# A change to a kernel

A Trainium2 kernel in raw Bass. Each change is traced through the code before it is run; then its result is given, and at the end why.

## The inputs

From the reference program:

~~~python
kernel_name = 'mk_rec_standalone_d1_rec_r8_b161b8'
~~~

The reference program's inputs, by name, type and shape:

~~~text
r_goby_idx: int32 [2048]
r_is_indel: int32 [2048]
r_matches_ref: int32 [2048]
r_from_seq: int32 [2048, 64]
r_to_seq: int32 [2048, 64]
r_count_fwd: int32 [2048]
r_count_rev: int32 [2048]
r_nwf_numbers: int32 [11, 2048, 32]
r_nwf_freqs: int32 [11, 2048, 32]
L0_rec_goby_emb: float32 [100, 4]
L0_rec_bool_emb: float32 [2, 2]
L0_rec_count_emb: float32 [12500, 5]
L0_rec_base_emb: float32 [85, 6]
L0_rec_seq_Wx: float32 [6, 256]
L0_rec_seq_Wh: float32 [64, 256]
L0_rec_seq_b: float32 [256]
L0_rec_nwf_num_emb: float32 [6, 1000, 4]
L0_rec_nwf_freq_emb: float32 [6, 1000, 4]
L0_rec_nwf_Wx: float32 [6, 8, 32]
L0_rec_nwf_Wh: float32 [6, 8, 32]
L0_rec_nwf_b: float32 [6, 32]
L0_rec_reduce_W: float32 [234, 64]
L0_rec_reduce_b: float32 [64]
~~~

## The kernel

This version passes the check below. Parts that the changes do not touch are left out, as marked.

~~~python
from contextlib import ExitStack
from itertools import zip_longest
import numpy as np
import concourse.bass as bass
from concourse import mybir
F32 = mybir.dt.float32
BF16 = mybir.dt.bfloat16
I32 = mybir.dt.int32
I16 = mybir.dt.int16
U8 = mybir.dt.uint8
ALU = mybir.AluOpType
ACT = mybir.ActivationFunctionType
P = 128
B = 2048
SLOTS = B // P
LANES = P
SEQ_T, NWF_T = 64, 32
TOK_ROWS = 96
SEQ_H, SEQ_E, VOCAB = 64, 6, 85
NWF_H, NWF_E, NWF_ROWS = 8, 8, 1000
FEATURES = 11
COLS = FEATURES * LANES
SETS = [(0, 2), (2, 2), (4, 2), (6, 2), (8, 1), (9, 2)]
NSETS = len(SETS)
# ... lines 25 to 36 stand in the diff
         ((1152, 256, ((5, 0, 256),)), (1024, 128, ((4, 0, 128),)))]
GATES = [(2, ACT.Tanh), (0, ACT.Sigmoid), (1, ACT.Sigmoid), (3, ACT.Sigmoid)]
FORGET = 2
PAIRS = []
for _m, (_f, _n) in enumerate(SETS):
    if _n == 2:
        PAIRS += [[(_ty, _m, (0, 1)), (_ty, _m, (2, 3))] for _ty in range(2)]
    else:
        PAIRS.append([(_ty, _m, (0, 1, 2, 3)) for _ty in range(2)])
NPAIRS = len(PAIRS)
ALL_PAIRS = NPAIRS * NWF_T
SET_LAST = [max(j for j, pair in enumerate(PAIRS) if pair[0][1] == m) for m in range(NSETS)]
SHARE = 2 * FEATURES * B // P
PAIRS_AT = [[] for _ in CELLS]
# ... lines 51 to 65 stand in the diff
    kind, step, k = CELLS[n]
# ... lines 67 to 72 stand in the diff
    _x = [("x", _r, _m) for _r, _m in SETS_AT[_n]]
    if CELLS[_n][0] == "seq":
        USES += [("gate", _n, 0), *_x, ("gate", _n, 1)]
        if later_seq(_n) is not None:
            USES.append(("sx", later_seq(_n)))
        USES.append(("gate", _n, 3))
    else:
# ... lines 80 to 96 stand in the diff
            return stack.enter_context(nc.sbuf_tensor(name, shape, dt))
        def sem(name):
            return ctx.enter_context(nc.semaphore(name))
# ... lines 100 to 106 stand in the diff
        seq_out_w = sb("seq_out_w", [P, OUT], F32)
        nwf_w = sb("nwf_w", [P, 2, NSETS, 4, 64], F32)
# ... lines 109 to 115 stand in the diff
        def gather_small(pool, places):
            for n, s in places:
                table = (goby_emb, bool_emb, bool_emb, count_emb, count_emb)[n]
                at, width = ((0, 4), (4, 2), (6, 2), (8, 5), (13, 5))[n]
                nc.gpsimd.indirect_dma_start(
# ... lines 121 to 128 stand in the diff
        seq_c = sb("seq_c", [P, 2, 2 * CH], F32)
        nwf_c = [sb(f"nwf_c{k}", [P, p[1] + q[1]], F32) for k, (p, q) in enumerate(PARTS)]
        nwf_x = sb("nwf_x", [P, 2, COLS], F32)
        seq_x = sb("seq_x", [P, X_RING, 2, CH], BF16)
        tok = sb("tok", [TOK_ROWS, 2, 4 * CH], BF16)
        seq_hot = sb("seq_hot", [TOK_ROWS, 2, 4 * CH], BF16)
        low = sb("low", [P, LOW_RING, 2, 4 * CH], BF16)
        high = sb("high", [P, HIGH_RING, 2, CH], U8)
        hot = sb("hot", [P, HOT_RING, 4, 2, CH], BF16)
        kept = sb("kept", [P, KEPT_RING, 2, CH], F32)
        gates = {g: sb(f"gate{g}", [P, 2, 2 * CH], F32) for g in (0, 1, 3)}
        ig = sb("ig", [P, 2 * CH], F32)
        tanh_c = sb("tanh_c", [P, 2 * CH], F32)
        raw = sb("raw", [P, 2, SHARE], I32)
        near = sb("near", [P, SHARE], I16)
        wrap = sb("wrap", [P, SHARE], I16)
        low_of = sb("low_of", [P, 2, SHARE], BF16)
        high_of = sb("high_of", [P, 2, SHARE], U8)
        W = SEQ_T * 2 * B // P
        tok_raw = gates[0][:, :, :].rearrange("p a c -> p (a c)").bitcast(I32)
        tok_near = gates[1][:, 0, :].bitcast(I16)
        tok_wrap = gates[1][:, 1, :].bitcast(I16)
        tok_of = gates[3][:, 0, :].bitcast(BF16)
        spare = kept[:, :, :, :].rearrange("p a b c -> p (a b c)")
        NT, XB = 2 * NSETS + 1, 4 * SEQ_H
        room = [0]
        def part_of(words):
            room[0] += words
            return spare[:, room[0] - words:room[0]]
        def by_table(flat):
            return flat.rearrange("p (n d) -> p n d", n=NT)
        tab_f, tab_r = by_table(part_of(NT * 32)), by_table(part_of(NT * 32))
# ... lines 161 to 173 stand in the diff
        s_few = sem("s_few")
        s_tokens = sem("s_tokens")
        s_cst = sem("s_cst")
        s_tables = sem("s_tables")
        s_x_w = sem("s_x_w")
        s_h_w = sem("s_h_w")
        s_rows = sem("s_rows")
        s_bias = sem("s_bias")
        s_late = sem("s_late")
        s_chain = sem("s_chain")
        s_few_idx = sem("s_few_idx")
        s_small_set = sem("s_small_set")
        tokens_made = sem("tokens_made")
        tokens_stored = sem("tokens_stored")
# ... lines 188 to 194 left out
        ab_done = sem("ab_done")
        f_ready = sem("f_ready")
        f_done = sem("f_done")
        low_here = [sem(f"low_here{n}") for n in range(LOW_RING)]
        high_here = [sem(f"high_here{n}") for n in range(HIGH_RING)]
        hot_ready = sem("hot_ready")
        looked_up = sem("looked_up")
        kept_ready = sem("kept_ready")
        ig_ready = sem("ig_ready")
        c_scaled = sem("c_scaled")
        c_ready = sem("c_ready")
        tanh_ready = sem("tanh_ready")
        h_ready = sem("h_ready")
# ... lines 208 to 215 stand in the diff
        def widths(n):
            kind, _, k = CELLS[n]
            return (CH, CH) if kind == "seq" else (PARTS[k][0][1], PARTS[k][1][1])
        def flat(bank):
            return bank[:, :, :].rearrange("p b c -> p (b c)")
        def in_sbuf(n):
            return slice(0, sum(widths(n)))
        def in_psum(n):
            wp, wq = widths(n)
            return slice(CH - wp, CH + wq)
        def h_of(n):
            kind, _, k = CELLS[n]
            return seq_h[:, k, :, :].rearrange("p b c -> p (b c)") if kind == "seq" else nwf_h[k][:, :]
        def c_of(n):
            kind, _, k = CELLS[n]
            return seq_c[:, k, :] if kind == "seq" else nwf_c[k][:, :]
        def begin_use(pe, what):
            at_least(pe, ab_done, USE[what] - 1)
            return ab[USE[what] % 2]
        def ab_is_done(eng, what):
            at_least(eng, ab_done, USE[what] + 1)
# ... lines 237 to 241 left out
        def in_range(dve, near, wrap, src, rows, to=None):
            link(dve, nc.vector.tensor_scalar(near, src, float(-rows), float(rows - 1), ALU.max, ALU.min))
            link(dve, nc.vector.tensor_scalar(wrap, near, 0.0, float(rows), ALU.is_lt, ALU.mult))
            return nc.vector.tensor_tensor(near if to is None else to, near, wrap, ALU.add)
        def make_few(dve):
# ... lines 247 to 253 stand in the diff
        def load_raw(sp, r):
            at_least(sp, digits_made, r - 1)
            sp.dma_start(raw[:, r % 2, :], indices[:, r, :]).then_inc(raw_here[r % 2], 16)
        def make_digits(dve, r):
            dve.wait_ge(raw_here[r % 2], 16 * (r // 2 + 1))
            link(dve, in_range(dve, near[:, :], wrap[:, :], raw[:, r % 2, :], NWF_ROWS))
            at_least(dve, digits_stored[r % 2], 32 * (r // 2))
            nc.vector.tensor_scalar(low_of[:, r % 2, :].bitcast(I16), near[:, :], 127, LOW_BITS,
                                    ALU.bitwise_and, ALU.bitwise_or)
            link(dve, nc.vector.tensor_scalar(wrap[:, :], near[:, :], 7, 7, ALU.logical_shift_right, ALU.bitwise_and))
            nc.vector.tensor_copy(high_of[:, r % 2, :], wrap[:, :]).then_inc(digits_made, 1)
        def store_digits(sp, r):
            sp.wait_ge(digits_made, r + 1)
            for to, of in ((low_dram, low_of), (high_dram, high_of)):
                sp.dma_start(to[r, :, :, :, :].rearrange("j g u c -> (j g u c)").rearrange("(p c) -> p c", p=P),
                             of[:, r % 2, :]).then_inc(digits_stored[r % 2], 16)
        def in_parts(dve, parts, left, rest):
            for part in range(3):
                link(dve, nc.vector.tensor_copy(parts(part), left))
                if part < 2:
                    link(dve, nc.vector.tensor_tensor(rest, left, parts(part), ALU.subtract))
                left, rest = rest, left
        def make_x_weights(dve):
            dve.wait_ge(s_cst, 16)
            dve.wait_ge(s_x_w, 16)
# ... lines 279 to 293 left out
        def load_tokens(sp, s):
            step, k = divmod(s, 2)
            at_least(sp, seq_hot_ready, s - 1)
            if s == 0:
                sp.wait_ge(tokens_stored, 16)
            sp.dma_start(tok[:, s % 2, :],
                         tok_dram[step:step + 1, 4 * k:4 * k + 4, :, :, :].rearrange("t h z o l -> t (h z o l)")
                         .to_broadcast([TOK_ROWS, 4 * CH])).then_inc(tok_here[s % 2], 16)
# ... lines 302 to 307 left out
        def seq_lookup(pe, s):
            at_least(pe, seq_hot_ready, s + 1)
            to = begin_use(pe, ("sx", s))
            view = seq_hot[:, s % 2, :].rearrange("p (q h z l) -> p q h z l", q=2, h=2, z=2)
            for q in range(2):
                for z in range(2):
                    for c in range(2):
                        last = nc.tensor.matmul(to[64 * z + 32 * c:64 * z + 32 * c + 32, q, :],
                                                seq_tab[0:TOK_ROWS, 32 * c:32 * c + 32], view[:, q, :, z, :],
                                                start=True, stop=True)
            last.then_inc(ab_ready, 1)
        def seq_store_x(act, s):
            act.wait_ge(ab_ready, USE["sx", s] + 1)
            nc.scalar.copy(seq_x[:, s % X_RING, :, :], ab[USE["sx", s] % 2][:, :, :]).then_inc(ab_done, 1)
        def load_pair(sp, p):
            step, j = divmod(p, NPAIRS)
            if j == 0:
                sp.wait_ge(digits_stored[step % 2], 32 * (step // 2 + 1))
            at_least(sp, hot_ready, p - LOW_RING + 1)
            sp.dma_start(low[:, p % LOW_RING, :, :],
                         low_dram[step:step + 1, j, :, :, :].rearrange("t (h g) u c -> t h (g u c)", h=2)
                         .to_broadcast([P, 2, 4 * CH])).then_inc(low_here[p % LOW_RING], 16)
            at_least(sp, kept_ready, p - HIGH_RING + 1)
            for g in range(4):
                sp.dma_start(high[32 * g:32 * g + 32, p % HIGH_RING, :, :].rearrange("p u c -> p (u c)"),
                             high_dram[step, j, g:g + 1, :, :].rearrange("g u c -> g (u c)")
                             .to_broadcast([32, 2 * CH])).then_inc(high_here[p % HIGH_RING], 16)
        def compare_pair(dve, p):
            at_least(dve, low_here[p % LOW_RING], 16 * (p // LOW_RING + 1))
            at_least(dve, looked_up, p - HOT_RING + 1)
            nc.vector.tensor_scalar(hot[:, p % HOT_RING, :, :, :].rearrange("p g u c -> p (g u c)"),
                                    low[:, p % LOW_RING, :, :].rearrange("p u c -> p (u c)"),
                                    cst[:, C_LOW:C_LOW + 1], None, ALU.is_equal).then_inc(hot_ready, 1)
        def look_up(pe, p):
            at_least(pe, hot_ready, p + 1)
            at_least(pe, kept_ready, p)
            for i, (ty, m, _) in enumerate(PAIRS[p % NPAIRS]):
                for part in range(3):
                    for g in range(4):
                        last = nc.tensor.matmul(e_ps[32 * g:32 * g + 32, i, :], tab[:, part, 2 * m + ty, :],
                                                hot[:, p % HOT_RING, g, i, :],
                                                start=(part == 0), stop=(part == 2))
            last.then_inc(looked_up, 1)
        def keep_wanted(dve, p):
            at_least(dve, high_here[p % HIGH_RING], 4 * 16 * (p // HIGH_RING + 1))
            at_least(dve, looked_up, p + 1)
            if p >= KEPT_RING:
                r, j = divmod(p - KEPT_RING, NPAIRS)
                dve.wait_ge(ab_ready, USE["x", r, PAIRS[j][0][1]] + 1)
            nc.vector.scalar_tensor_tensor(out=kept[:, p % KEPT_RING, :, :].rearrange("p u c -> p (u c)"),
# ... lines 358 to 360 left out
                                           op0=ALU.is_equal, op1=ALU.mult).then_inc(kept_ready, 1)
        def set_input(pe, r, m):
            first, last_pair = SET_LAST[m] - (SETS[m][1] == 2), SET_LAST[m]
            at_least(pe, kept_ready, NPAIRS * r + last_pair + 1)
            to = begin_use(pe, ("x", r, m))
# ... lines 366 to 368 left out
            for ty, k, q, p, i in units:
                last = nc.tensor.matmul(to[32 * q:32 * q + 32, 0, 0:n], cst[:, C_RED + 32 * ty:C_RED + 32 * ty + 32],
                                        kept[:, (NPAIRS * r + p) % KEPT_RING, i, k * n:(k + 1) * n],
                                        start=(ty == 0), stop=(ty == 1))
            last.then_inc(ab_ready, 1)
# ... lines 374 to 376 left out
        def store_x(act, r, m):
            f, count = SETS[m]
            what = ("x", r, m)
            act.wait_ge(ab_ready, USE[what] + 1)
            nc.scalar.copy(nwf_x[:, r % 2, f * LANES:(f + count) * LANES],
                           ab[USE[what] % 2][:, 0, 0:count * LANES]).then_inc(ab_done, 1)
# ... lines 383 to 385 left out
        def gate(pe, n, g):
            kind, step, k = CELLS[n]
            place = GATES[g][0]
            h = h_of(n)
            wp = widths(n)[0]
            if g == 0:
# ... lines 392 to 395 left out
                if step:
                    at_least(pe, h_ready, NUMBER[kind, step - 1, k] + 1)
                    if kind == "nwf":
                        pe.wait_ge(q_moved[k], 32 * step)
            if g == FORGET:
                at_least(pe, c_ready, n)
                bank = f_ps
            else:
                bank = begin_use(pe, ("gate", n, g))
            def tiles(lhs, rhs, spans, start, stop):
                for block, span in enumerate(spans):
                    if span is None:
                        continue
                    a, b = span
                    for half in range(2):
                        rows = slice(64 * half, 64 * half + 64)
                        to = 64 * (half ^ block)
                        cols = slice(CH - wp + a, CH - wp + b) if block == 0 else slice(CH + a, CH + b)
                        last = nc.tensor.matmul(flat(bank)[to:to + 64, cols], lhs(rows, half, block),
                                                rhs(rows, block, a, b), start=start, stop=stop)
                return last
            def h_rhs(rows, block, a, b):
                if kind == "nwf" and block:
                    return nwf_hq[k][rows, a:b]
                return h[rows, wp * block + a:wp * block + b]
# ... lines 421 to 438 stand in the diff
            wp = widths(n)[0]
            if kind == "seq":
                return [(block, CH * block, CH, None) for block in range(2)]
            return [(block, wp * block + a, c, nwf_bias[:, m, GATES[g][0]:GATES[g][0] + 1])
                    for block in range(2) for m, a, c in PARTS[k][block][2]]
        def at_h(to, of, parts, function):
            for block, a, c, bias in parts:
                for half in range(2):
                    rows = slice(64 * half, 64 * half + 64) if block else slice(0, P)
                    there = slice(64 - 64 * half, 128 - 64 * half) if block else rows
                    if block or not half:
                        last = nc.scalar.activation(to[rows, a:a + c], of[there, a:a + c], function,
                                                    bias=0.0 if bias is None else bias[there, :])
            return last
        def in_place(to, of, n, g):
            if CELLS[n][0] == "seq":
                return nc.scalar.activation(to, of, GATES[g][1])
            for _, a, c, bias in pieces(n, g):
                last = nc.scalar.activation(to[:, a:a + c], of[:, a:a + c], GATES[g][1], bias=bias)
            return last
        def activate(act, n, g):
            what = ("gate", n, g)
            act.wait_ge(ab_ready, USE[what] + 1)
            at_least(act, h_ready if g == 3 else ig_ready, n - 1)
            to, of = gates[g][:, n % 2, in_sbuf(n)], flat(ab[USE[what] % 2])[:, in_psum(n)]
            if g == 3 and CELLS[n][0] == "seq":
                last = at_h(to, of, pieces(n, g), GATES[g][1])
            else:
                last = in_place(to, of, n, g)
            last.then_inc(ab_done, 1)
# ... lines 469 to 472 left out
        def input_product(pool, n):
# ... lines 474 to 476 left out
            nc.gpsimd.tensor_tensor(ig[:, cols], gates[0][:, n % 2, cols], gates[1][:, n % 2, cols],
                                    ALU.mult).then_inc(ig_ready, 1)
        def scale_c(dve, n):
            if n == 0:
                dve.wait_ge(state_set, 1)
            dve.wait_ge(f_done, n + 1)
            f = flat(f_ps)[:, in_psum(n)]
            nc.vector.tensor_tensor(f, c_of(n), f, ALU.mult).then_inc(c_scaled, 1)
# ... lines 485 to 489 left out
        def tanh_of(act, n):
            wp, wq = widths(n)
            at_least(act, c_ready, n + 1)
            at_least(act, h_ready, n)
            if CELLS[n][0] == "seq":
                last = at_h(tanh_c[:, in_sbuf(n)], c_of(n), [(0, 0, wp, None), (1, wp, wq, None)], ACT.Tanh)
            else:
                last = nc.scalar.activation(tanh_c[:, in_sbuf(n)], c_of(n), ACT.Tanh)
            last.then_inc(tanh_ready, 1)
        def new_h(pool, n):
            cols = in_sbuf(n)
            at_least(pool, tanh_ready, n + 1)
            ab_is_done(pool, ("gate", n, 3))
            kind, step, k = CELLS[n]
            if kind == "nwf" and step:
# ... lines 505 to 512 stand in the diff
                .to_broadcast([P, NSETS * 4, 8, 8]), ALU.mult).then_inc(nwf_w_ready, 1)
        def move_q(sp, n):
            _, step, k = CELLS[n]
            wp, wq = widths(n)
            sp.wait_ge(h_ready, n + 1)
            for half in range(2):
                sp.dma_start(nwf_hq[k][64 * half:64 * half + 64, :], nwf_h[k][64 - 64 * half:128 - 64 * half, wp:wp + wq]
                             ).then_inc(q_moved[k], 16)
# ... lines 521 to 564 stand in the diff
                    if n >= 2 and CELLS[n - 2][0] == "nwf" and CELLS[n - 2][1] + 1 < NWF_T:
                        move_q(sp, n - 2)
                    if n - 1 in ROUND_AT:
# ... lines 568 to 580 stand in the diff
                                 y[:, 8 * z:8 * z + 8, :]).then_inc(y_stored, 16)
                sp.wait_ge(y_stored, 32)
# ... lines 583 to 594 stand in the diff
                    compare_pair(dve, p)
                for n in range(NCELLS):
                    if n:
                        add_c(dve, n - 1)
                    pairs = PAIRS_AT[n]
                    compared = [p + HOT_RING for p in pairs if p + HOT_RING < ALL_PAIRS]
                    for p in pairs[:1]:
                        keep_wanted(dve, p)
                    if later_seq(n) is not None:
# ... lines 604 to 657 stand in the diff
                for n in range(NCELLS):
                    is_seq = CELLS[n][0] == "seq"
                    if not is_seq:
                        store_sets(act, n)
                    activate(act, n, 0)
# ... lines 663 to 673 left out
                    if n == LAST_SEQ + 1:
                        act.wait_ge(ab_ready, USE[("small",)] + 1)
                        act.wait_ge(hot_ready, ALL_PAIRS)
                        nc.scalar.copy(small, ab[USE[("small",)] % 2][:, 0, :]).then_inc(ab_done, 1)
                tanh_of(act, LAST)
            @block.tensor
# ... lines 680 to 686 stand in the diff
                        pe.wait_ge(nwf_w_ready, 2)
                    pairs = PAIRS_AT[n]
                    if CELLS[n][0] == "seq":
                        gate(pe, n, 0)
                        for p in pairs[:1]:
# ... lines 692 to 705 left out
                    if n == LAST_SEQ + 1:
                        pe.wait_ge(s_gather, 16 * len(SMALL))
                        to = begin_use(pe, ("small",))
                        rows = small_rows[:, :, :].rearrange("b s d -> b (s d)")
                        for q in range(4):
# ... lines 711 to 729 stand in the diff
    p = np.arange(P)
    quarter, high, dim = p // 32, (p % 32) // 4, p % 4
    for ty in range(2):
        c[p, C_RED + 32 * ty + 8 * quarter + 4 * ty + dim] = 1.0
    c[:, C_DIAG:C_DIAG + 64] = (p[:, None] % 64) // 8 == np.arange(64)[None, :] // 8
# ... lines 735 to 740 stand in the diff
    return c
def laid_out(f):
    few = np.stack([f[k] for k in ("r_goby_idx", "r_is_indel", "r_matches_ref", "r_count_fwd", "r_count_rev")])
    seqs = np.stack([f["r_from_seq"], f["r_to_seq"]]).reshape(2, LANES, 2, 4, 2, SEQ_T)
    tokens = seqs.transpose(5, 2, 3, 0, 4, 1).reshape(P, SEQ_T * 2 * B // P)
    kinds = [f[k].reshape(FEATURES, LANES, 4, 4, NWF_T) for k in ("r_nwf_numbers", "r_nwf_freqs")]
    stream = np.empty((NWF_T, NPAIRS, 4, 2, CH), np.int32)
    for j, pair in enumerate(PAIRS):
        for u, (ty, m, quads) in enumerate(pair):
            first, count = SETS[m]
            unit = kinds[ty][first:first + count, :, quads[0]:quads[-1] + 1]
            stream[:, j, :, u, :] = unit.transpose(4, 3, 2, 0, 1).reshape(NWF_T, 4, CH)
    indices = stream.reshape(NWF_T, P, SHARE).transpose(1, 0, 2)
    tables = np.zeros((P, 2 * NSETS + 1, 32), np.float32)
    for ty, k in enumerate(("L0_rec_nwf_num_emb", "L0_rec_nwf_freq_emb")):
        for m in range(NSETS):
            for a in range(8):
                part = f[k][m, a * P:min((a + 1) * P, NWF_ROWS), :]
                tables[:part.shape[0], 2 * m + ty, 4 * a:4 * a + 4] = part
    tables[:VOCAB, 2 * NSETS, :SEQ_E] = f["L0_rec_base_emb"]
    seq_x_w = np.zeros((2, 64, 4 * SEQ_H), np.float32)
    seq_x_w[:, :X_ROWS, :] = np.tile(f["L0_rec_seq_Wx"], (9, 1))
    seq_x_w[:, X_ROWS:X_ROWS + 3, :] = f["L0_rec_seq_b"]
    seq_h_w = np.tile(f["L0_rec_seq_Wh"], (2, 1)).reshape(P, 4, SEQ_H)
    by_row = [np.tile(f[k].transpose(1, 0, 2).reshape(NWF_H, NSETS * 4, 8), (8, 1, 1))
              for k in ("L0_rec_nwf_Wh", "L0_rec_nwf_Wx")]
# ... lines 767 to 778 stand in the diff
    nc = bacc.Bacc("TRN2", target_bir_lowering=False, num_devices=1)
    arrays, args = {}, []
    for name, a in zip(_NAMES, laid_out({k: np.asarray(v) for k, v in inputs.items()})):
        a = np.ascontiguousarray(a)
        arrays[f"in_{name}"] = a
        args.append(nc.dram_tensor(f"in_{name}", a.shape, mybir.dt.from_np(a.dtype), kind="ExternalInput").ap())
    args.append(nc.dram_tensor("out_y", (B, OUT), F32, kind="ExternalOutput").ap())
# ... lines 786 to 788 left out
~~~

## The check

Each version is built for the chip and then run in the instruction-level simulator with its race detector on. The run must end, and the outputs must be finite and agree with the reference within bounds. A version can fail by a data race, a semaphore race, a deadlock, NaN or inf, wrong values, a read of memory that it has not written, or a refusal by the build. The simulator fills memory that was never written with NaN and refuses most reads of bytes that still belong to an earlier tile.

## Change 1, to the kernel above

~~~diff
--- before.py
+++ after.py
@@ -25,12 +25,12 @@
 OUT = 64
 CH = 512
 CELLS = []
-for _r in range(NWF_T + 1):
-    for _p in range(2):
-        if _r < NWF_T:
-            CELLS += [("seq", 2 * _r + _p, 0), ("seq", 2 * _r + _p, 1)]
-        if _r:
-            CELLS.append(("nwf", _r - 1, _p))
+for _r in range(NWF_T):
+    CELLS += [("seq", 2 * _r, 0), ("seq", 2 * _r, 1)]
+    if _r:
+        CELLS.append(("nwf", _r - 1, 1))
+    CELLS += [("seq", 2 * _r + 1, 0), ("seq", 2 * _r + 1, 1), ("nwf", _r, 0)]
+CELLS.append(("nwf", NWF_T - 1, 1))
 NCELLS = len(CELLS)
 NUMBER = {x: n for n, x in enumerate(CELLS)}
 PARTS = [((0, 512, ((0, 0, 256), (1, 256, 256))), (512, 512, ((2, 0, 256), (3, 256, 256)))),
@@ -51,15 +51,15 @@
 SETS_AT = [[] for _ in CELLS]
 for _r in range(NWF_T):
     _j = NPAIRS * _r
-    _share = [3, 3, 3, 2] if _r == 0 else [2, 2, 2, 2, 2, 1]
+    _share = [2, 2, 2, 2, 3] if _r == 0 else [2, 2, 1, 2, 2, 2]
     _first = NUMBER["seq", 2 * _r, 0]
     for _k, _n in enumerate(_share):
         PAIRS_AT[_first + _k] = list(range(_j, _j + _n))
         _j += _n
         SETS_AT[_first + _k + 1] += [(_r, m) for m in range(NSETS)
                                      if _j - _n <= NPAIRS * _r + SET_LAST[m] < _j]
-FIRST_ROUNDS = 2
-ROUND_AT = {(2 if _r == 2 else NUMBER["nwf", _r - 3, 1]): _r for _r in range(FIRST_ROUNDS, NWF_T)}
+FIRST_ROUNDS = 1
+ROUND_AT = {(0, 3)[_r - 1] if _r < 3 else NUMBER["nwf", _r - 3, 1]: _r for _r in range(FIRST_ROUNDS, NWF_T)}
 AHEAD, X_RING = 2, 3
 LOW_RING, HIGH_RING, HOT_RING, KEPT_RING = 4, 5, 2, 4
 def later_seq(n):
@@ -67,6 +67,7 @@
     s = 2 * step + k + AHEAD
     return s if kind == "seq" and s < 2 * SEQ_T else None
 LAST = NCELLS - 1
+FIRST_NWF = NUMBER["nwf", 0, 0]
 LAST_SEQ = NUMBER["seq", SEQ_T - 1, 1]
 USES = [("sx", _s) for _s in range(AHEAD)]
 for _n in range(NCELLS):
@@ -80,17 +81,16 @@
         USES += [*_x, ("gate", _n, 0), ("gate", _n, 1), ("gate", _n, 3)]
     if _n == LAST_SEQ + 1:
         USES.append(("small",))
+USES.append("dense")
 USE = {x: n for n, x in enumerate(USES)}
 LOW_BASE, LOW_BITS = 128.0, 0x4300
-SMALL_DIMS = 19
-REST = FEATURES * NWF_H + SMALL_DIMS
 X_ROWS = 9 * SEQ_E
-C_ID, C_RED, C_DIAG, C_LOW, C_HIGH, C_SEQ, C_XP, C_ALL = 0, 128, 192, 256, 257, 258, 259, 262
+C_ID, C_RED, C_DIAG, C_LOW, C_HIGH, C_SEQ, C_XP, C_SLOT, C_QUARTER, C_ALL = 0, 128, 192, 256, 257, 258, 259, 262, 266, 270
 def at_least(eng, sem, value):
     if value > 0:
         eng.wait_ge(sem, value)
 def build(nc, few, tokens, indices, goby_emb, bool_emb, count_emb, tables, seq_x_w, seq_h_w, rows, bias, rest_rows,
-          seq_rows, consts, out):
+          seq_rows, dense_rows, consts, out):
     ctx = ExitStack()
     with ctx:
         def sb(name, shape, dt, stack=ctx):
@@ -100,7 +100,6 @@
         low_dram = nc.dram_tensor("low_digits", [NWF_T, NPAIRS, 4, 2, CH], BF16, kind="Internal").ap()
         high_dram = nc.dram_tensor("high_digits", [NWF_T, NPAIRS, 4, 2, CH], U8, kind="Internal").ap()
         tok_dram = nc.dram_tensor("seq_tokens", [SEQ_T, SLOTS // 2, 2, 2, LANES], BF16, kind="Internal").ap()
-        h_dram = nc.dram_tensor("last_h", [SLOTS, NWF_H, COLS], F32, kind="Internal").ap()
         cst = sb("cst", [P, C_ALL], F32)
         seq_wh = sb("seq_wh", [P, 4, SEQ_H], F32)
         seq_wx = sb("seq_wx", [P, 4, SEQ_H], BF16)
@@ -109,7 +108,8 @@
         nwf_bias = sb("nwf_bias", [P, NSETS, 4], F32)
         tab = sb("tab", [P, 3, 2 * NSETS, 32], BF16)
         seq_tab = sb("seq_tab", [P, 64], BF16)
-        rest_w = sb("rest_w", [REST, OUT], F32)
+        rest_w = sb("rest_w", [P, OUT], F32)
+        small_w = sb("small_w", [P, 4, OUT], F32)
         small_rows = sb("small_rows", [P, SLOTS, 32], F32)
         few_idx = sb("few_idx", [P, 5, SLOTS], I32)
         nwf_rows = sb("nwf_rows", [P, 2, NSETS * 4, 8], F32)
@@ -121,8 +121,7 @@
                     out=small_rows[:, s, at:at + width], out_offset=None, in_=table,
                     in_offset=bass.IndirectOffsetOnAxis(ap=few_idx[:, n, s:s + 1], axis=0)).then_inc(s_gather, 16)
         SMALL = [(n, s) for n in range(5) for s in range(SLOTS)]
-        EARLY = 8
-        LATE = 1
+        FIRST_GATHER = 8
         seq_h = sb("seq_h", [P, 2, 2, CH], F32)
         nwf_h = [sb(f"nwf_h{k}", [P, p[1] + q[1]], F32) for k, (p, q) in enumerate(PARTS)]
         nwf_hq = [sb(f"nwf_hq{k}", [P, q[1]], F32) for k, (p, q) in enumerate(PARTS)]
@@ -161,13 +160,16 @@
         tab_p = part_of(3 * NT * 16).bitcast(BF16).rearrange("p (j n d) -> p j n d", j=3, n=NT)
         xb_f, xb_r, xb_s, xb_t = (part_of(XB) for _ in range(4))
         xb_p = part_of(3 * XB // 2).bitcast(BF16).rearrange("p (j c) -> p j c", j=3)
-        few_in = part_of(5 * SLOTS).bitcast(I32).rearrange("p (n s) -> p n s", n=5)
-        few_f = part_of(5 * SLOTS).rearrange("p (n s) -> p n s", n=5)
+        few_in = sb("few_in", [P, 5, SLOTS], I32)
+        few_f = sb("few_f", [P, 5, SLOTS], F32)
         end = low[:, :, :, :].rearrange("p a b c -> p (a b c)").bitcast(F32)
-        y_at, rest_at = 4 * LANES, 4 * LANES + SLOTS * OUT
+        y_at = 4 * LANES
+        rows_at = y_at + SLOTS * OUT
+        dense_at = rows_at + FEATURES * OUT
         small = end[:, 0:y_at]
-        y = end[:, y_at:rest_at].rearrange("b (s o) -> b s o", s=SLOTS)
-        rest = end[0:REST, rest_at:rest_at + B].rearrange("k (s b) -> k s b", s=SLOTS)
+        y = end[:, y_at:rows_at].rearrange("b (s o) -> b s o", s=SLOTS)
+        dense_row = end[:, rows_at:dense_at].rearrange("p (f o) -> p f o", f=FEATURES)
+        dense_w = end[:, dense_at:dense_at + 4 * FEATURES * OUT].rearrange("p (f s o) -> p f s o", f=FEATURES, s=4)
         ab = [ctx.enter_context(nc.psum_tensor(f"ab{n}", [P, 2, CH], F32)) for n in range(2)]
         f_ps = ctx.enter_context(nc.psum_tensor("f_ps", [P, 2, CH], F32))
         e_ps = ctx.enter_context(nc.psum_tensor("e_ps", [P, 2, CH], F32))
@@ -208,8 +210,10 @@
         q_moved = [sem(f"q_moved{k}") for k in range(2)]
         state_set = sem("state_set")
         nwf_w_ready = sem("nwf_w_ready")
-        h_in_dram = [sem(f"h_in_dram{c}") for c in range(2)]
-        rest_here = sem("rest_here")
+        dense_here = sem("dense_here")
+        dense_ready = sem("dense_ready")
+        dense_step = sem("dense_step")
+        small_w_ready = sem("small_w_ready")
         y_summed = sem("y_summed")
         y_ready = sem("y_ready")
         y_stored = sem("y_stored")
@@ -247,7 +251,7 @@
             dve.wait_ge(s_few, 16)
             for a, b, rows in ((0, 1, 100), (1, 3, 2), (3, 5, 12500)):
                 link(dve, in_range(dve, few_f[:, a:b, :], few_idx[:, a:b, :], few_in[:, a:b, :], rows))
-            nc.vector.tensor_copy(few_idx[:, :, :], few_f).then_inc(s_few_idx, 1)
+            nc.vector.tensor_copy(few_idx[:, :, :], few_f[:, :, :]).then_inc(s_few_idx, 1)
         def make_tokens(dve):
             dve.wait_ge(s_tokens, 16)
             in_range(dve, tok_near, tok_wrap, tok_raw, VOCAB, tok_of).then_inc(tokens_made, 1)
@@ -421,18 +425,20 @@
             if kind == "seq":
                 x = seq_x[:, (2 * step + k) % X_RING, :, :]
                 every = ((0, CH), (0, CH))
-                tiles(lambda rows, half, block: seq_wx[rows, place, :],
-                      lambda rows, block, a, b: x[rows, block, a:b], every, True, False)
-                last = tiles(lambda rows, half, block: seq_wh[rows, place, :], h_rhs, every, False, True)
+                last = tiles(lambda rows, half, block: seq_wx[rows, place, :],
+                             lambda rows, block, a, b: x[rows, block, a:b], every, True, not step)
+                if step:
+                    last = tiles(lambda rows, half, block: seq_wh[rows, place, :], h_rhs, every, False, True)
             else:
                 x = nwf_x[:, step % 2, :]
                 for sets in zip_longest(*(block[2] for block in PARTS[k])):
                     spans = [s and (s[1], s[1] + s[2]) for s in sets]
-                    tiles(lambda rows, half, block: nwf_w[rows, 1 - half, sets[block][0], place, :],
-                          lambda rows, block, a, b: x[rows, PARTS[k][block][0] + a:PARTS[k][block][0] + b],
-                          spans, True, False)
-                    last = tiles(lambda rows, half, block: nwf_w[rows, half, sets[block][0], place, :],
-                                 h_rhs, spans, False, True)
+                    last = tiles(lambda rows, half, block: nwf_w[rows, 1 - half, sets[block][0], place, :],
+                                 lambda rows, block, a, b: x[rows, PARTS[k][block][0] + a:PARTS[k][block][0] + b],
+                                 spans, True, not step)
+                    if step:
+                        last = tiles(lambda rows, half, block: nwf_w[rows, half, sets[block][0], place, :],
+                                     h_rhs, spans, False, True)
             last.then_inc(f_ready if g == FORGET else ab_ready, 1)
         def pieces(n, g):
             kind, _, k = CELLS[n]
@@ -505,8 +511,8 @@
                 pool.wait_ge(q_moved[k], 32 * step)
             nc.gpsimd.tensor_tensor(h_of(n), gates[3][:, n % 2, cols], tanh_c[:, cols],
                                     ALU.mult).then_inc(h_ready, 1)
-        def place_nwf_w(pool, z):
-            nc.gpsimd.tensor_tensor(
+        def place_nwf_w(dve, z):
+            nc.vector.tensor_tensor(
                 nwf_w[:, z, :, :, :].rearrange("p m g (s u) -> p (m g) s u", u=8),
                 nwf_rows[:, z, :, None, :].to_broadcast([P, NSETS * 4, 8, 8]),
                 cst[:, None, C_DIAG:C_DIAG + 64].rearrange("p o (s u) -> p o s u", u=8)
@@ -521,44 +527,52 @@
         def load_later(sp, p):
             if p < ALL_PAIRS:
                 load_pair(sp, p)
-        def regroup_h(queue, part):
-            kind, step, k = "nwf", NWF_T - 1, part
-            queue.wait_ge(h_ready, NUMBER[kind, step, k] + 1)
+        def place_dense_w(dve):
+            dve.wait_ge(dense_here, 16)
+            nc.vector.tensor_tensor(dense_w, dense_row[:, :, None, :].to_broadcast([P, FEATURES, 4, OUT]),
+                                    cst[:, None, C_SLOT:C_SLOT + 4, None].to_broadcast([P, FEATURES, 4, OUT]),
+                                    ALU.mult).then_inc(dense_ready, 1)
+        def place_small_w(dve):
+            dve.wait_ge(s_late, 32)
+            nc.vector.tensor_tensor(small_w[:, :, :], rest_w[:, None, :].to_broadcast([P, 4, OUT]),
+                                    cst[:, C_QUARTER:C_QUARTER + 4, None].to_broadcast([P, 4, OUT]),
+                                    ALU.mult).then_inc(small_w_ready, 1)
+        def sums_of(quad):
+            bank = e_ps if quad < 2 else ab[USE["dense"] % 2]
+            return bank[:, quad % 2, 0:4 * OUT]
+        def dense_nwf(pe, k):
+            pe.wait_ge(h_ready, NUMBER["nwf", NWF_T - 1, k] + 1)
             (pat, wp, _), (qat, wq, _) = PARTS[k]
-            queue.dma_start(h_dram[:, :, pat:pat + wp].rearrange("s u c -> (s u) c"), nwf_h[k][:, 0:wp]
-                            ).then_inc(h_in_dram[k], 16)
-            for half in range(2):
-                queue.dma_start(h_dram[8 * half:8 * half + 8, :, qat:qat + wq].rearrange("s u c -> (s u) c"),
-                                nwf_h[k][64 - 64 * half:128 - 64 * half, wp:wp + wq]).then_inc(h_in_dram[k], 16)
-            queue.wait_ge(h_in_dram[k], 48)
-            for j in range(min(pat, qat) // LANES, (min(pat, qat) + wp + wq) // LANES):
-                queue.dma_start(rest[NWF_H * j:NWF_H * j + NWF_H, :, :],
-                                h_dram[:, :, j * LANES:(j + 1) * LANES].rearrange("s u b -> u s b")
-                                ).then_inc(rest_here, 16)
+            for block, at, w, a in ((0, pat, wp, 0), (1, qat, wq, wp)):
+                pe.wait_ge(dense_step, 2 * k + block + 1)
+                for j in range(w // LANES):
+                    for r in range(4):
+                        rows = slice(32 * r, 32 * r + 32)
+                        last = nc.tensor.matmul(sums_of(r ^ (2 * block)), nwf_h[k][rows, a + j * LANES:a + (j + 1) * LANES],
+                                                dense_w[rows, at // LANES + j, :, :].rearrange("p s o -> p (s o)"),
+                                                start=False, stop=(k == 1 and block == 1 and j == w // LANES - 1),
+                                                skip_group_check=True)
+                last.then_inc(dense_step, 1)
         with nc.Block() as block:
             @block.sync
             def _(sp):
-                sp.dma_start(few_in, few).then_inc(s_few, 16)
-                sp.dma_start(tok_raw, tokens).then_inc(s_tokens, 16)
-                for r in range(FIRST_ROUNDS):
+                for r in range(2):
                     load_raw(sp, r)
-                sp.wait_ge(tokens_made, 1)
-                sp.dma_start(tok_dram.rearrange("t (k h) z o l -> (t k) (h z o l)", k=2), tok_of
-                             ).then_inc(tokens_stored, 16)
                 store_digits(sp, 0)
-                for s in range(2):
-                    load_tokens(sp, s)
-                load_pair(sp, 0)
-                store_digits(sp, 1)
-                for p in range(1, LOW_RING):
+                for p in range(LOW_RING):
                     load_pair(sp, p)
-                for r in range(FIRST_ROUNDS, FIRST_ROUNDS + 2):
-                    load_raw(sp, r)
+                sp.dma_start(few_in[:, :, :], few).then_inc(s_few, 16)
+                load_raw(sp, 2)
                 for s in range(2, 2 + AHEAD):
                     load_tokens(sp, s)
+                for dst, src in ((rest_w[:, :], rest_rows), (seq_out_w[:, :], seq_rows)):
+                    sp.dma_start(dst, src).then_inc(s_late, 16)
                 for n in range(NCELLS):
                     for p in PAIRS_AT[n]:
                         load_later(sp, p + LOW_RING)
+                    if n == LAST_SEQ + 1:
+                        sp.wait_ge(hot_ready, ALL_PAIRS)
+                        sp.dma_start(end[:, rows_at:dense_at], dense_rows).then_inc(dense_here, 16)
                     s = later_seq(n)
                     if s is not None and s + 2 < 2 * SEQ_T:
                         load_tokens(sp, s + 2)
@@ -568,13 +582,6 @@
                         store_digits(sp, ROUND_AT[n - 1])
                         if ROUND_AT[n - 1] + 2 < NWF_T:
                             load_raw(sp, ROUND_AT[n - 1] + 2)
-                ab_is_done(sp, ("small",))
-                for s in range(4):
-                    sp.dma_start(rest[FEATURES * NWF_H:REST, s::4, :],
-                                 small[32 * s:32 * s + SMALL_DIMS, :].rearrange("d (q b) -> d q b", q=4)
-                                 ).then_inc(rest_here, 16)
-                for part in range(2):
-                    regroup_h(sp, part)
                 for z in range(2):
                     sp.wait_ge(y_ready, z + 1)
                     sp.dma_start(out.rearrange("(b s) o -> b s o", s=SLOTS)[:, 8 * z:8 * z + 8, :],
@@ -583,12 +590,10 @@
             @block.vector
             def _(dve):
                 nc.vector.memset(seq_tab[:, :], 0.0)
-                make_few(dve)
+                make_digits(dve, 0)
                 make_tokens(dve)
-                make_digits(dve, 0)
                 make_x_weights(dve)
                 make_tables(dve)
-                make_digits(dve, 1)
                 for s in range(AHEAD):
                     seq_compare(dve, s)
                 for p in range(HOT_RING):
@@ -604,54 +609,64 @@
                         seq_compare(dve, later_seq(n))
                     if n in ROUND_AT:
                         make_digits(dve, ROUND_AT[n])
+                    if n == 1:
+                        make_few(dve)
+                        dve.wait_ge(s_rows, 16)
+                    elif n in (2, 3):
+                        place_nwf_w(dve, n - 2)
+                    elif n == 6:
+                        place_small_w(dve)
                     for p in compared[:2]:
                         compare_pair(dve, p)
                     for p in pairs[1:]:
                         keep_wanted(dve, p)
                     for p in compared[2:]:
                         compare_pair(dve, p)
+                    if n == LAST:
+                        place_dense_w(dve)
                     scale_c(dve, n)
                 add_c(dve, LAST)
+                dve.wait_ge(dense_step, 5)
                 for z in range(2):
-                    dve.wait_ge(y_summed, z + 1)
-                    nc.vector.tensor_scalar(y[:, 8 * z:8 * z + 8, :].rearrange("b s o -> b (s o)"), e_ps[:, z, :],
+                    nc.vector.tensor_scalar(y[:, 8 * z:8 * z + 8, :].rearrange("b (q s) o -> b q (s o)", q=2),
+                                            (e_ps, ab[USE["dense"] % 2])[z][:, :, 0:4 * OUT],
                                             0.0, None, ALU.max).then_inc(y_ready, 1)
             @block.gpsimd
             def _(pool):
                 nc.gpsimd.memset(small_rows[:, :, :], 0.0).then_inc(s_small_set, 1)
                 pool.wait_ge(s_small_set, 1)
                 nc.gpsimd.memset(small_rows[:, :, 18:19], 1.0).then_inc(s_small_set, 1)
-                nc.gpsimd.memset(seq_h[:, :, :, :], 0.0)
                 nc.gpsimd.memset(seq_c[:, :, :], 0.0)
                 for k in range(2):
-                    nc.gpsimd.memset(nwf_h[k][:, :], 0.0)
-                    nc.gpsimd.memset(nwf_hq[k][:, :], 0.0)
                     last = nc.gpsimd.memset(nwf_c[k][:, :], 0.0)
                 last.then_inc(state_set, 1)
-                pool.wait_ge(s_cst, 16)
-                pool.wait_ge(s_rows, 16)
-                for z in range(2):
-                    place_nwf_w(pool, z)
                 pool.wait_ge(s_small_set, 2)
-                pool.wait_ge(s_few_idx, 1)
-                gather_small(pool, SMALL[:EARLY])
                 for n in range(NCELLS):
+                    if 0 < n <= FIRST_NWF:
+                        new_h(pool, n - 1)
                     if later_seq(n) is not None:
                         pool.wait_ge(seq_hot_ready, later_seq(n) + 1)
                     for p in PAIRS_AT[n][:2][-1:]:
                         pool.wait_ge(hot_ready, min(p + HOT_RING + 1, ALL_PAIRS))
                     input_product(pool, n)
-                    if n:
+                    if n > FIRST_NWF:
                         new_h(pool, n - 1)
-                    gather_small(pool, SMALL[EARLY + LATE * n:EARLY + LATE * (n + 1)])
+                    if n == FIRST_GATHER:
+                        pool.wait_ge(s_few_idx, 1)
+                    if n >= FIRST_GATHER:
+                        gather_small(pool, SMALL[n - FIRST_GATHER:n - FIRST_GATHER + 1])
                 new_h(pool, LAST)
             @block.scalar
             def _(act):
-                for dst, src, there in ((cst[:, :], consts, s_cst), (xb_f, seq_x_w, s_x_w),
+                for dst, src, there in ((tok_raw, tokens, s_tokens), (cst[:, :], consts, s_cst), (xb_f, seq_x_w, s_x_w),
                                         (tab_f, tables, s_tables), (seq_wh[:, :, :], seq_h_w, s_h_w),
-                                        (nwf_rows[:, :, :, :], rows, s_rows), (nwf_bias[:, :, :], bias, s_bias),
-                                        (rest_w[:, :], rest_rows, s_late), (seq_out_w[:, :], seq_rows, s_late)):
+                                        (nwf_rows[:, :, :, :], rows, s_rows), (nwf_bias[:, :, :], bias, s_bias)):
                     act.dma_start(dst, src).then_inc(there, 16)
+                act.wait_ge(tokens_made, 1)
+                act.dma_start(tok_dram.rearrange("t (k h) z o l -> (t k) (h z o l)", k=2), tok_of
+                              ).then_inc(tokens_stored, 16)
+                for s in range(AHEAD):
+                    load_tokens(act, s)
                 for s in range(AHEAD):
                     seq_store_x(act, s)
                 act.wait_ge(s_bias, 16)
@@ -680,7 +695,6 @@
             def _(pe):
                 for s in range(AHEAD):
                     seq_lookup(pe, s)
-                pe.wait_ge(state_set, 1)
                 pe.wait_ge(s_h_w, 16)
                 for n in range(NCELLS):
                     if n == NUMBER["nwf", 0, 0]:
@@ -711,19 +725,24 @@
                             last = nc.tensor.transpose(to[:, 0, q * LANES:(q + 1) * LANES], rows[:, q * P:(q + 1) * P],
                                                        cst[:, C_ID:C_ID + P])
                         last.then_inc(ab_ready, 1)
-                y_ps = [e_ps[:, z, :].rearrange("b (s o) -> b s o", s=8) for z in range(2)]
                 pe.wait_ge(s_late, 32)
                 pe.wait_ge(h_ready, LAST_SEQ + 1)
+                pe.wait_ge(kept_ready, ALL_PAIRS)
+                begin_use(pe, "dense")
                 for s in range(SLOTS):
                     k, block, at = s // 8, s % 8 // 4, s % 4 * LANES
-                    nc.tensor.matmul(y_ps[s // 8][:, s % 8, :], seq_h[:, k, block, at:at + LANES], seq_out_w[:, :],
-                                     start=(s % 8 == 0), stop=False, skip_group_check=True)
-                pe.wait_ge(rest_here, 16 * (4 + FEATURES))
-                for s in range(SLOTS):
-                    last = nc.tensor.matmul(y_ps[s // 8][:, s % 8, :], rest[:, s, :], rest_w[:, :],
-                                            start=False, stop=(s % 8 == 7), skip_group_check=True)
-                    if s % 8 == 7:
-                        last.then_inc(y_summed, 1)
+                    nc.tensor.matmul(sums_of(s // 4)[:, s % 4 * OUT:(s % 4 + 1) * OUT], seq_h[:, k, block, at:at + LANES],
+                                     seq_out_w[:, :], start=(s % 4 == 0), stop=False, skip_group_check=True)
+                ab_is_done(pe, ("small",))
+                pe.wait_ge(small_w_ready, 1)
+                for q in range(4):
+                    last = nc.tensor.matmul(sums_of(q), small[:, q * LANES:(q + 1) * LANES],
+                                            small_w[:, :, :].rearrange("p s o -> p (s o)"),
+                                            start=False, stop=False, skip_group_check=True)
+                last.then_inc(dense_step, 1)
+                pe.wait_ge(dense_ready, 1)
+                for k in range(2):
+                    dense_nwf(pe, k)
 def constants():
     c = np.zeros((P, C_ALL), np.float32)
     c[:, C_ID:C_ID + P] = np.eye(P, dtype=np.float32)
@@ -735,6 +754,8 @@
     c[:, C_LOW] = LOW_BASE + p
     c[:, C_HIGH] = high
     c[:, C_SEQ] = np.where(p < VOCAB, p, -1)
+    c[:, C_QUARTER:C_QUARTER + 4] = p[:, None] // 32 == np.arange(4)[None, :]
+    c[:, C_SLOT:C_SLOT + 4] = (p[:, None] % 32) // 8 == np.arange(4)[None, :]
     row = p % 64
     for j in range(3):
         c[:, C_XP + j] = (row // (3 * SEQ_E) == j) * (row < X_ROWS) + (row == X_ROWS + j)
@@ -767,12 +788,14 @@
     rows = np.stack([np.concatenate(by_row), np.concatenate(by_row[::-1])], axis=1)
     bias = np.tile(f["L0_rec_nwf_b"].reshape(NSETS, 4, NWF_H).transpose(2, 0, 1), (SLOTS, 1, 1))
     w, b = f["L0_rec_reduce_W"], f["L0_rec_reduce_b"]
-    rest_rows = np.concatenate([w[146:234], w[0:8], w[136:146], b[None, :]])
+    rest_rows = np.zeros((4, 32, OUT), np.float32)
+    rest_rows[:, :19] = np.concatenate([w[0:8], w[136:146], b[None, :]])
+    dense_rows = np.tile(w[146:234].reshape(FEATURES, NWF_H, OUT).transpose(1, 0, 2), (SLOTS, 1, 1))
     return [few.reshape(5, P, SLOTS).transpose(1, 0, 2), tokens, indices, f["L0_rec_goby_emb"], f["L0_rec_bool_emb"],
-            f["L0_rec_count_emb"], tables, seq_x_w.reshape(P, 4 * SEQ_H), seq_h_w, rows, bias, rest_rows, w[8:136],
-            constants()]
+            f["L0_rec_count_emb"], tables, seq_x_w.reshape(P, 4 * SEQ_H), seq_h_w, rows, bias, rest_rows.reshape(P, OUT), w[8:136],
+            dense_rows.reshape(P, FEATURES * OUT),            constants()]
 _NAMES = ["few", "tokens", "indices", "goby_emb", "bool_emb", "count_emb", "tables", "seq_x_w", "seq_h_w", "rows",
-          "bias", "rest_rows", "seq_rows", "consts"]
+          "bias", "rest_rows", "seq_rows", "dense_rows", "consts"]
 def kernel(**inputs):
     import concourse.bacc as bacc
     from concourse.bass_utils import run_bass_kernel_spmd
~~~

### Trace

1. The diff, hunk by hunk.
 - CELLS is reordered; `_share`, `FIRST_ROUNDS` and `ROUND_AT` change.
 - `USES` gains "dense". cst grows by C_SLOT and C_QUARTER (262 to 270 columns).
 - `h_dram` and `rest` go. `small_w`, `few_in`, `few_f`, `dense_row` and `dense_w` arrive, the last two inside `low` through `end`.
 - Semaphores `dense_here`, `dense_ready`, `dense_step` and `small_w_ready` arrive.
 - Recurrent matmuls are skipped at step 0, and the memsets of seq_h, nwf_h and nwf_hq go.
 - `place_nwf_w` moves to VectorE. The regroup through DRAM becomes matmuls in `dense_nwf`, into e_ps and one ab buffer.
 - Start-up loads are reordered between the sync and scalar queues. GpSimd changes the `new_h` order and the gathers.
 - Host arrays `rest_rows` and `dense_rows` change.

2. Cells by hand. Round 0 gives seq at 0,1,2,3 and nwf(0,0) at 4. Then seq at 5,6, nwf(0,1) at 7, seq at 8,9, nwf(1,0) at 10, period 6. The last are seq 188,189, nwf(31,0) at 190, nwf(31,1) at 191. So NCELLS=192, FIRST_NWF=4, LAST_SEQ=189.
 NPAIRS is 11 and SET_LAST is [1,3,5,7,8,10]. Round 0 pairs are 0,1|2,3|4,5|6,7|8,9,10 at cells 0..4, so sets 0..3 land at cells 1..4 and sets 4,5 at 5. nwf(0,0) needs sets 0..3, the last in its own cell, where `USES += [*_x, ("gate"...` puts x first. Round 1 has 11,12|13,14|15|16,17|18,19|20,21 at cells 5..10; sets land at 6,7,9,10,10,11. nwf(1,0) at 10 has its four. Round 31 ends with set 5 at cell 191, in range.

3. Does the four-deep kept ring stall? `keep_wanted` waits for the set of pair p-4. In cell 4, keep(10) waits for x(0,3), which needs kept_ready 8, reached in cell 3. Keep(12) in cell 5 waits for x(0,4), needing kept_ready 9. Keep(19) in cell 9 waits for x(1,2), needing 17. Keep(21) in cell 10 waits for x(1,3), needing 19. None needs the pair that waits for it. Part of the tensor stream's cell body is left out, so its `look_up` position is not checked here.
 The compares in cell 4 are 10,11, then keeps 9,10, then compare 12, which needs looked_up 11; each lookup has its kept count. No cycle.

4. Digit rounds. ROUND_AT is {0:1, 3:2, 7:3, 13:4, ..., 175:31}. Sync stores round r one cell later: 1, 4, 8, 6r-10. Pair 11 is loaded when p=7, at cell 3, after store 1 at cell 1. Pair 22 is loaded at cell 9, store 2 at 4. For general r the load is at 6r-3, after 6r-10. Store r+2 on the same semaphore comes at 6r+2, after the wait for r. `load_raw(3)` waits for digits_made 2. Both raw buffers are consumed before reuse.

5. Start-up deadlock? Scalar issues tok_raw, cst, xb_f, tables and the rest before `act.wait_ge(tokens_made, 1)`. VectorE runs `make_digits(dve, 0)`, fed by sync without a wait, then `make_tokens`. Scalar stores tok_of, then `load_tokens(act, 0)` waits for tokens_stored 16, which also precedes scalar's writes over gates[3]. Sync waits only for digits_made and digits_stored before its pairs, then load_tokens(2) waits for seq_hot_ready 1.
 tok_here[0] gets increments from scalar (s=0) and sync (s=2). The second follows seq_hot_ready 1, which follows the first wait, so no semaphore mixing. Sync's read of tok_dram is ordered by the same chain.

6. Removed memsets: is any unwritten h read? `if step:` guards the h matmuls; the x matmul then carries `stop=not step`. nwf_hq is first read at step 1, behind `pe.wait_ge(q_moved[k], 32 * step)`. For nwf(0,0) the move is issued at sync n=6 and read at cell 10. c is still zeroed and `scale_c` waits for state_set. Closed.

7. `place_nwf_w` on VectorE: cst is waited for in `make_x_weights`, and s_rows at n==1. The two increments come at n=2,3, and the tensor queue waits for 2 at cell 4. VectorE's cells 2 and 3 need nothing from cell 4. SBUF operands with three free dimensions; legal.
 few_in arrives before sync's cell loop, make_few runs at n==1, and gathers start at n=8, one per cell to n=87: 80 in all, matching `16 * len(SMALL)`.

8. `new_h(n-1)` before `input_product(n)` for n=1..4. It needs tanh_ready n, hence c_ready n, hence add_c(n-1), which needs ig_ready n from the product of cell n-1, issued earlier. At n=5 the order flips, giving product 5 then h 4; none is dropped or doubled. A visible wait on hot_ready at n=4 is 12, compare 11 of cell 4. Closed.

9. Reuse of `low` by `end`. It has 8192 fp32 words; dense_w ends at 2240+2816=5056. Sync waits `hot_ready, ALL_PAIRS` at n=190 before the dense_rows load, and the last compares are at cell 189. Scalar's small copy has the same wait. dense_w is written by VectorE at n=191 after dense_here. Each low load was awaited by its compare.

10. PSUM. Quads 0,1 are the e_ps banks, quads 2,3 the banks of ab[USE["dense"]%2]. `pe.wait_ge(kept_ready, ALL_PAIRS)` frees e_ps; begin_use frees the ab buffer, whose last user is two uses back. `start=(s % 4 == 0)` clears each bank once, and the later three slots, at other columns, overwrite on clear bits, as the Trainium skill's PSUM page describes.
 Can two row tiles meet in one bank? That page forbids it. Within a block, r maps to its own bank r^(2*block), the same over j. Between blocks the mapping changes, and `pe.wait_ge(dense_step, 2 * k + block + 1)` stands there. Small raises it to 1, blocks to 2,3,4,5. One increment on the last matmul suffices, since the skill's TensorE page says matmuls complete in program order. VectorE waits for 5.

11. Values. small's partition is 32*s'+d and its column q*128+b; small_w selects p//32==s, so q and s give slot 4q+s. Row order w[0:8], w[136:146], bias matches dims 0..18; the pads are zero. nwf_h has partition 8*slot+unit, block 1 with halves swapped, hence r^2. C_SLOT picks (p%32)//8. Features at//128+j are 0..3, 4..7, 9..10, 8, matching w[146:234] tiled by unit. Final stop is on j=0 of k=1 block 1 for all four r, one per bank. The output views are [128,2,256] on both sides.

12. Space. Full-width SBUF tensors sum to about 197,300 bytes per partition, under the about 208 KiB usable. `_NAMES` has 15 entries and the list returns 15 arrays in build's order. Start partitions 0,32,64,96 are those the skill allows for row tiles.

13. No fault was found. The riskiest access is the K=32 matmuls accumulating from different row tiles into shared banks, closed by the dense_step wait before each block. What remains is the left-out tensor and scalar cell bodies under the new cell order. Forecast: it passes.

Verdict before the run: it passes the check (chance of passing: 83 in 100).

### Result

The version passed the check.

## Why change 1 passed

A near version failed with a data race:

~~~text
PsumBankConflict: PSUM bank conflict (core 0): PE WRITE(e_ps) and the earlier PE WRITE(e_ps) both use PSUM bank 6, partitions 0-31, and nothing orders them: the earlier instruction is PE instruction #18117 and engine PE is only synchronized with PE instructions through #18076. PSUM collision: two Tensor Engine matmuls from different row tiles (stationary operands at SBUF partitions 0 and 32, tiling mode 32x128) write the same PSUM bank quadrant (partitions 0-127 and 0-127) without ordering. The PE array runs different row tiles of one tiling mode concurrently; on trn2 this is NRT error 1004 (PSUM_COLLISION) at 4 or more fp32 columns per matmul and silently wrong sums at 1-2 columns.
[cut]
~~~

From that version to this one:

~~~diff
--- before.py
+++ after.py
@@ -82,8 +82,9 @@
     if _n == LAST_SEQ + 1:
         USES.append(("small",))
+USES.append("dense")
 USE = {x: n for n, x in enumerate(USES)}
 LOW_BASE, LOW_BITS = 128.0, 0x4300
 X_ROWS = 9 * SEQ_E
-C_ID, C_RED, C_DIAG, C_LOW, C_HIGH, C_SEQ, C_XP, C_SLOT, C_ALL = 0, 128, 192, 256, 257, 258, 259, 262, 266
+C_ID, C_RED, C_DIAG, C_LOW, C_HIGH, C_SEQ, C_XP, C_SLOT, C_QUARTER, C_ALL = 0, 128, 192, 256, 257, 258, 259, 262, 266, 270
 def at_least(eng, sem, value):
     if value > 0:
@@ -109,4 +110,5 @@
         seq_tab = sb("seq_tab", [P, 64], BF16)
         rest_w = sb("rest_w", [P, OUT], F32)
+        small_w = sb("small_w", [P, 4, OUT], F32)
         small_rows = sb("small_rows", [P, SLOTS, 32], F32)
         few_idx = sb("few_idx", [P, 5, SLOTS], I32)
@@ -211,4 +213,6 @@
         dense_here = sem("dense_here")
         dense_ready = sem("dense_ready")
+        dense_step = sem("dense_step")
+        small_w_ready = sem("small_w_ready")
         y_summed = sem("y_summed")
         y_ready = sem("y_ready")
@@ -529,20 +533,25 @@
                                     cst[:, None, C_SLOT:C_SLOT + 4, None].to_broadcast([P, FEATURES, 4, OUT]),
                                     ALU.mult).then_inc(dense_ready, 1)
-        def dense_nwf(pe, k, last_part):
+        def place_small_w(dve):
+            dve.wait_ge(s_late, 32)
+            nc.vector.tensor_tensor(small_w[:, :, :], rest_w[:, None, :].to_broadcast([P, 4, OUT]),
+                                    cst[:, C_QUARTER:C_QUARTER + 4, None].to_broadcast([P, 4, OUT]),
+                                    ALU.mult).then_inc(small_w_ready, 1)
+        def sums_of(quad):
+            bank = e_ps if quad < 2 else ab[USE["dense"] % 2]
+            return bank[:, quad % 2, 0:4 * OUT]
+        def dense_nwf(pe, k):
             pe.wait_ge(h_ready, NUMBER["nwf", NWF_T - 1, k] + 1)
             (pat, wp, _), (qat, wq, _) = PARTS[k]
-            blocks = [(0, pat, wp, 0), (1, qat, wq, wp)]
-            for block, at, w, a in blocks:
+            for block, at, w, a in ((0, pat, wp, 0), (1, qat, wq, wp)):
+                pe.wait_ge(dense_step, 2 * k + block + 1)
                 for j in range(w // LANES):
-                    f = at // LANES + j
                     for r in range(4):
                         rows = slice(32 * r, 32 * r + 32)
-                        to = r ^ (2 * block)
-                        end_of_bank = last_part and block == 1 and j == w // LANES - 1 and to % 2 == 1
-                        last = nc.tensor.matmul(e_ps[:, to // 2, to % 2 * 256:to % 2 * 256 + 256],
-                                                nwf_h[k][rows, a + j * LANES:a + (j + 1) * LANES],
-                                                dense_w[rows, f, :, :].rearrange("p s o -> p (s o)"),
-                                                start=False, stop=end_of_bank, skip_group_check=True)
-            return last
+                        last = nc.tensor.matmul(sums_of(r ^ (2 * block)), nwf_h[k][rows, a + j * LANES:a + (j + 1) * LANES],
+                                                dense_w[rows, at // LANES + j, :, :].rearrange("p s o -> p (s o)"),
+                                                start=False, stop=(k == 1 and block == 1 and j == w // LANES - 1),
+                                                skip_group_check=True)
+                last.then_inc(dense_step, 1)
         with nc.Block() as block:
             @block.sync
@@ -606,4 +615,6 @@
                     elif n in (2, 3):
                         place_nwf_w(dve, n - 2)
+                    elif n == 6:
+                        place_small_w(dve)
                     for p in compared[:2]:
                         compare_pair(dve, p)
@@ -616,7 +627,8 @@
                     scale_c(dve, n)
                 add_c(dve, LAST)
-                dve.wait_ge(y_summed, 1)
+                dve.wait_ge(dense_step, 5)
                 for z in range(2):
-                    nc.vector.tensor_scalar(y[:, 8 * z:8 * z + 8, :].rearrange("b s o -> b (s o)"), e_ps[:, z, :],
+                    nc.vector.tensor_scalar(y[:, 8 * z:8 * z + 8, :].rearrange("b (q s) o -> b q (s o)", q=2),
+                                            (e_ps, ab[USE["dense"] % 2])[z][:, :, 0:4 * OUT],
                                             0.0, None, ALU.max).then_inc(y_ready, 1)
             @block.gpsimd
@@ -714,20 +726,22 @@
                                                        cst[:, C_ID:C_ID + P])
                         last.then_inc(ab_ready, 1)
-                y_ps = [e_ps[:, z, :].rearrange("b (s o) -> b s o", s=8) for z in range(2)]
                 pe.wait_ge(s_late, 32)
                 pe.wait_ge(h_ready, LAST_SEQ + 1)
                 pe.wait_ge(kept_ready, ALL_PAIRS)
+                begin_use(pe, "dense")
                 for s in range(SLOTS):
                     k, block, at = s // 8, s % 8 // 4, s % 4 * LANES
-                    nc.tensor.matmul(y_ps[s // 8][:, s % 8, :], seq_h[:, k, block, at:at + LANES], seq_out_w[:, :],
-                                     start=(s % 8 == 0), stop=False, skip_group_check=True)
+                    nc.tensor.matmul(sums_of(s // 4)[:, s % 4 * OUT:(s % 4 + 1) * OUT], seq_h[:, k, block, at:at + LANES],
+                                     seq_out_w[:, :], start=(s % 4 == 0), stop=False, skip_group_check=True)
                 ab_is_done(pe, ("small",))
-                for s in range(SLOTS):
-                    rows, at = slice(s % 4 * 32, s % 4 * 32 + 32), s // 4 * LANES
-                    nc.tensor.matmul(y_ps[s // 8][:, s % 8, :], small[rows, at:at + LANES], rest_w[rows, :],
-                                     start=False, stop=False, skip_group_check=True)
+                pe.wait_ge(small_w_ready, 1)
+                for q in range(4):
+                    last = nc.tensor.matmul(sums_of(q), small[:, q * LANES:(q + 1) * LANES],
+                                            small_w[:, :, :].rearrange("p s o -> p (s o)"),
+                                            start=False, stop=False, skip_group_check=True)
+                last.then_inc(dense_step, 1)
                 pe.wait_ge(dense_ready, 1)
-                dense_nwf(pe, 0, False)
-                dense_nwf(pe, 1, True).then_inc(y_summed, 1)
+                for k in range(2):
+                    dense_nwf(pe, k)
 def constants():
     c = np.zeros((P, C_ALL), np.float32)
@@ -741,4 +755,5 @@
     c[:, C_HIGH] = high
     c[:, C_SEQ] = np.where(p < VOCAB, p, -1)
+    c[:, C_QUARTER:C_QUARTER + 4] = p[:, None] // 32 == np.arange(4)[None, :]
     c[:, C_SLOT:C_SLOT + 4] = (p[:, None] % 32) // 8 == np.arange(4)[None, :]
     row = p % 64
~~~

The easiest place to break is the final sum, where 32-row matmuls from row tiles 0, 32, 64 and 96 accumulate without any engine but PE in between. The near version sent different row tiles into one bank. Its `dense_nwf` used `e_ps[:, to // 2, ...]`, so r=0 and r=1 shared a bank. Its small loop took `small[rows, at:at + LANES]` with `s % 4 * 32` into `y_ps[s // 8]`. The message names row tiles 0 and 32 in mode 32x128 on e_ps, bank 6, unordered. Which of the two loops supplied the pair is not named; both write that bank from row tiles 0 and 32, and the small loop comes first in the code.

This version gives each r its own bank through `sums_of(r ^ (2 * block))`, over e_ps and the "dense" ab buffer. The mapping changes between blocks, so `pe.wait_ge(dense_step, 2 * k + block + 1)` waits for the previous block's last matmul. The small product is now a full 128-row contraction through the masked `small_w`, and its increment is the one the first block waits for.

The rule, that different row tiles of one tiling mode must not write one bank quadrant unordered, stands in the message and in the Trainium skill's PSUM page. That page's TensorE counterpart says matmuls complete in program order, so one increment on the last suffices.

The trace in hindsight. The forecast was right. Step 10 decided it: it asked whether two row tiles meet in one bank and closed it with `sums_of(r ^ (2 * block))` and the `dense_step` wait, the fault the near version shows. No step that bears on the verdict is found false. Step 1 is wrong in one detail: `few_in` and `few_f` do not arrive, they stood in `spare` before and now have tensors of their own. Recounts agree: FIRST_NWF 4, LAST_SEQ 189, 80 gathers at cells 8 to 87, `dense_w` ending at word 5056 of 8192, blocks raising `dense_step` to 2, 3, 4 and 5, about 197,300 bytes. Steps 3 and 13 left the omitted tensor and scalar cell bodies open; the pass settles that in the simulator, not on a chip (not run).

To carry over. When a contraction is split into 32-row matmuls of one tiling mode that accumulate in PSUM, list the row tile and bank quadrants of each, and require one row tile per bank quadrant, or a semaphore wait on the last matmul or an explicit drain wherever that mapping changes.
